# Retuned pacing of the embedding-row gathers on the Pool queue and of the TensorE warm-up before the first tile

A Trainium2 kernel in raw Bass, reviewed for correctness before it was run.

## The reference

~~~python
import numpy as np
import jax
import jax.numpy as jnp
def _softmax(x, axis=-1):
    return jax.nn.softmax(x, axis=axis)
def _gelu(x):
    return jax.nn.gelu(x, approximate=True)
def _silu(x):
    return jax.nn.silu(x)
def _sigmoid(x):
    return jax.nn.sigmoid(x)
def _layernorm(x, axis=-1, eps=1e-05):
    m = jnp.mean(x, axis=axis, keepdims=True)
    v = jnp.var(x, axis=axis, keepdims=True)
    return (x - m) / jnp.sqrt(v + eps)
def _scatter_add(tgt, idx, src, axis=0):
    return tgt.at[idx].add(src)
def _segment_sum(src, seg, n):
    return jax.ops.segment_sum(src, seg, n)
kernel_name = 'mk_dlrm_tower_d1_rec_r8_af9abd'
def setup_inputs(seed: int=0):
    np.random.seed(seed)
    _w = jnp.asarray
    def _rec_inputs():
        import jax
        import jax.numpy as jnp
        _tk = jax.random.key(seed)
        dense_ctx = jax.random.normal(jax.random.fold_in(_tk, 190), (512, 16), jnp.float32)
        ids = jnp.stack([jax.random.randint(jax.random.fold_in(_tk, 200 + f), (512,), 0, v, jnp.int32) for f, v in enumerate([125000, 1000, 1250, 12500, 1250, 1000, 125000, 1250, 1000, 1000, 1000, 12500, 125000, 12500, 1250, 125000, 12500, 1250, 1250, 125000, 1250, 1250, 12500, 1000, 12500, 125000, 1250, 125000, 12500, 125000, 125000, 1250, 1000, 125000, 1000, 125000, 12500, 1250, 12500])], axis=1)
        tbl_0 = 0.05 * jax.random.normal(jax.random.fold_in(_tk, 500 + 0), (125000, 16), jnp.float32)
        tbl_1 = 0.05 * jax.random.normal(jax.random.fold_in(_tk, 500 + 1), (1000, 16), jnp.float32)
        tbl_2 = 0.05 * jax.random.normal(jax.random.fold_in(_tk, 500 + 2), (1250, 16), jnp.float32)
        tbl_3 = 0.05 * jax.random.normal(jax.random.fold_in(_tk, 500 + 3), (12500, 16), jnp.float32)
        tbl_4 = 0.05 * jax.random.normal(jax.random.fold_in(_tk, 500 + 4), (1250, 16), jnp.float32)
        tbl_5 = 0.05 * jax.random.normal(jax.random.fold_in(_tk, 500 + 5), (1000, 16), jnp.float32)
        tbl_6 = 0.05 * jax.random.normal(jax.random.fold_in(_tk, 500 + 6), (125000, 16), jnp.float32)
        tbl_7 = 0.05 * jax.random.normal(jax.random.fold_in(_tk, 500 + 7), (1250, 16), jnp.float32)
        tbl_8 = 0.05 * jax.random.normal(jax.random.fold_in(_tk, 500 + 8), (1000, 16), jnp.float32)
        tbl_9 = 0.05 * jax.random.normal(jax.random.fold_in(_tk, 500 + 9), (1000, 16), jnp.float32)
        tbl_10 = 0.05 * jax.random.normal(jax.random.fold_in(_tk, 500 + 10), (1000, 16), jnp.float32)
        tbl_11 = 0.05 * jax.random.normal(jax.random.fold_in(_tk, 500 + 11), (12500, 16), jnp.float32)
        tbl_12 = 0.05 * jax.random.normal(jax.random.fold_in(_tk, 500 + 12), (125000, 16), jnp.float32)
        tbl_13 = 0.05 * jax.random.normal(jax.random.fold_in(_tk, 500 + 13), (12500, 16), jnp.float32)
        tbl_14 = 0.05 * jax.random.normal(jax.random.fold_in(_tk, 500 + 14), (1250, 16), jnp.float32)
        tbl_15 = 0.05 * jax.random.normal(jax.random.fold_in(_tk, 500 + 15), (125000, 16), jnp.float32)
        tbl_16 = 0.05 * jax.random.normal(jax.random.fold_in(_tk, 500 + 16), (12500, 16), jnp.float32)
        tbl_17 = 0.05 * jax.random.normal(jax.random.fold_in(_tk, 500 + 17), (1250, 16), jnp.float32)
        tbl_18 = 0.05 * jax.random.normal(jax.random.fold_in(_tk, 500 + 18), (1250, 16), jnp.float32)
        tbl_19 = 0.05 * jax.random.normal(jax.random.fold_in(_tk, 500 + 19), (125000, 16), jnp.float32)
        tbl_20 = 0.05 * jax.random.normal(jax.random.fold_in(_tk, 500 + 20), (1250, 16), jnp.float32)
        tbl_21 = 0.05 * jax.random.normal(jax.random.fold_in(_tk, 500 + 21), (1250, 16), jnp.float32)
        tbl_22 = 0.05 * jax.random.normal(jax.random.fold_in(_tk, 500 + 22), (12500, 16), jnp.float32)
        tbl_23 = 0.05 * jax.random.normal(jax.random.fold_in(_tk, 500 + 23), (1000, 16), jnp.float32)
        tbl_24 = 0.05 * jax.random.normal(jax.random.fold_in(_tk, 500 + 24), (12500, 16), jnp.float32)
        tbl_25 = 0.05 * jax.random.normal(jax.random.fold_in(_tk, 500 + 25), (125000, 16), jnp.float32)
        tbl_26 = 0.05 * jax.random.normal(jax.random.fold_in(_tk, 500 + 26), (1250, 16), jnp.float32)
        tbl_27 = 0.05 * jax.random.normal(jax.random.fold_in(_tk, 500 + 27), (125000, 16), jnp.float32)
        tbl_28 = 0.05 * jax.random.normal(jax.random.fold_in(_tk, 500 + 28), (12500, 16), jnp.float32)
        tbl_29 = 0.05 * jax.random.normal(jax.random.fold_in(_tk, 500 + 29), (125000, 16), jnp.float32)
        tbl_30 = 0.05 * jax.random.normal(jax.random.fold_in(_tk, 500 + 30), (125000, 16), jnp.float32)
        tbl_31 = 0.05 * jax.random.normal(jax.random.fold_in(_tk, 500 + 31), (1250, 16), jnp.float32)
        tbl_32 = 0.05 * jax.random.normal(jax.random.fold_in(_tk, 500 + 32), (1000, 16), jnp.float32)
        tbl_33 = 0.05 * jax.random.normal(jax.random.fold_in(_tk, 500 + 33), (125000, 16), jnp.float32)
        tbl_34 = 0.05 * jax.random.normal(jax.random.fold_in(_tk, 500 + 34), (1000, 16), jnp.float32)
        tbl_35 = 0.05 * jax.random.normal(jax.random.fold_in(_tk, 500 + 35), (125000, 16), jnp.float32)
        tbl_36 = 0.05 * jax.random.normal(jax.random.fold_in(_tk, 500 + 36), (12500, 16), jnp.float32)
        tbl_37 = 0.05 * jax.random.normal(jax.random.fold_in(_tk, 500 + 37), (1250, 16), jnp.float32)
        tbl_38 = 0.05 * jax.random.normal(jax.random.fold_in(_tk, 500 + 38), (12500, 16), jnp.float32)
        _rk = jax.random.fold_in(_tk, 7)
        W_top1 = 0.0606339 * jax.random.normal(jax.random.fold_in(_tk, 801), (272, 512), jnp.float32)
        W_top2 = 0.0441942 * jax.random.normal(jax.random.fold_in(_tk, 802), (512, 256), jnp.float32)
        W_top3 = 0.0625 * jax.random.normal(jax.random.fold_in(_tk, 803), (256, 1), jnp.float32)
        b_top1 = jnp.zeros((512,), jnp.float32)
        b_top2 = jnp.zeros((256,), jnp.float32)
        return (dense_ctx, ids, tbl_0, tbl_1, tbl_2, tbl_3, tbl_4, tbl_5, tbl_6, tbl_7, tbl_8, tbl_9, tbl_10, tbl_11, tbl_12, tbl_13, tbl_14, tbl_15, tbl_16, tbl_17, tbl_18, tbl_19, tbl_20, tbl_21, tbl_22, tbl_23, tbl_24, tbl_25, tbl_26, tbl_27, tbl_28, tbl_29, tbl_30, tbl_31, tbl_32, tbl_33, tbl_34, tbl_35, tbl_36, tbl_37, tbl_38, W_top1, b_top1, W_top2, b_top2, W_top3)
    dense_ctx, ids, tbl_0, tbl_1, tbl_2, tbl_3, tbl_4, tbl_5, tbl_6, tbl_7, tbl_8, tbl_9, tbl_10, tbl_11, tbl_12, tbl_13, tbl_14, tbl_15, tbl_16, tbl_17, tbl_18, tbl_19, tbl_20, tbl_21, tbl_22, tbl_23, tbl_24, tbl_25, tbl_26, tbl_27, tbl_28, tbl_29, tbl_30, tbl_31, tbl_32, tbl_33, tbl_34, tbl_35, tbl_36, tbl_37, tbl_38, W_top1, b_top1, W_top2, b_top2, W_top3 = _rec_inputs()
    def _L0_rec_setup():
        import jax, jax.numpy as jnp
        import numpy as np
        B, M0, D = (256, 39, 16)
        CIN_SIZE = [128, 128]
        def _cin(inputs, weights):
            X0 = inputs
            Xi = inputs
            res = []
            for W in weights:
                mi = Xi.shape[1]
                z = jnp.einsum('bmd,bnd->bdmn', X0, Xi)
                z = z.reshape(z.shape[0], z.shape[1], M0 * mi)
                Xi = jnp.einsum('bdp,po->bod', z, W)
                res.append(Xi)
            res = jnp.concatenate(res, axis=1)
            return jnp.sum(res, axis=-1)
        key = jax.random.key(seed)
        k1, k2, k3 = jax.random.split(key, 3)
        inputs = jax.random.normal(k1, (B, M0, D), dtype=jnp.float32)
        W0 = jax.random.normal(k2, (M0 * M0, CIN_SIZE[0]), dtype=jnp.float32) * 0.05
        W1 = jax.random.normal(k3, (M0 * CIN_SIZE[0], CIN_SIZE[1]), dtype=jnp.float32) * 0.05
        return {'inputs': inputs, 'W0': W0, 'W1': W1}
    _L0_rec_all = _L0_rec_setup()
    _L0_rec_in = {k: v for k, v in _L0_rec_all.items() if k in ('W0', 'W1')}
    del _L0_rec_all
    return {'dense_ctx': dense_ctx, 'ids': ids, 'tbl_0': tbl_0, 'tbl_1': tbl_1, 'tbl_2': tbl_2, 'tbl_3': tbl_3, 'tbl_4': tbl_4, 'tbl_5': tbl_5, 'tbl_6': tbl_6, 'tbl_7': tbl_7, 'tbl_8': tbl_8, 'tbl_9': tbl_9, 'tbl_10': tbl_10, 'tbl_11': tbl_11, 'tbl_12': tbl_12, 'tbl_13': tbl_13, 'tbl_14': tbl_14, 'tbl_15': tbl_15, 'tbl_16': tbl_16, 'tbl_17': tbl_17, 'tbl_18': tbl_18, 'tbl_19': tbl_19, 'tbl_20': tbl_20, 'tbl_21': tbl_21, 'tbl_22': tbl_22, 'tbl_23': tbl_23, 'tbl_24': tbl_24, 'tbl_25': tbl_25, 'tbl_26': tbl_26, 'tbl_27': tbl_27, 'tbl_28': tbl_28, 'tbl_29': tbl_29, 'tbl_30': tbl_30, 'tbl_31': tbl_31, 'tbl_32': tbl_32, 'tbl_33': tbl_33, 'tbl_34': tbl_34, 'tbl_35': tbl_35, 'tbl_36': tbl_36, 'tbl_37': tbl_37, 'tbl_38': tbl_38, 'W_top1': W_top1, 'b_top1': b_top1, 'W_top2': W_top2, 'b_top2': b_top2, 'W_top3': W_top3, 'L0_rec_W0': _L0_rec_in['W0'], 'L0_rec_W1': _L0_rec_in['W1']}
def reference(dense_ctx, ids, tbl_0, tbl_1, tbl_2, tbl_3, tbl_4, tbl_5, tbl_6, tbl_7, tbl_8, tbl_9, tbl_10, tbl_11, tbl_12, tbl_13, tbl_14, tbl_15, tbl_16, tbl_17, tbl_18, tbl_19, tbl_20, tbl_21, tbl_22, tbl_23, tbl_24, tbl_25, tbl_26, tbl_27, tbl_28, tbl_29, tbl_30, tbl_31, tbl_32, tbl_33, tbl_34, tbl_35, tbl_36, tbl_37, tbl_38, W_top1, b_top1, W_top2, b_top2, W_top3, L0_rec_W0, L0_rec_W1):
    import jax
    import jax.numpy as jnp
    def _L0_rec_ref(inputs, W0, W1):
        import jax, jax.numpy as jnp
        import numpy as np
        B, M0, D = (256, 39, 16)
        CIN_SIZE = [128, 128]
        def _cin(inputs, weights):
            X0 = inputs
            Xi = inputs
            res = []
            for W in weights:
                mi = Xi.shape[1]
                z = jnp.einsum('bmd,bnd->bdmn', X0, Xi)
                z = z.reshape(z.shape[0], z.shape[1], M0 * mi)
                Xi = jnp.einsum('bdp,po->bod', z, W)
                res.append(Xi)
            res = jnp.concatenate(res, axis=1)
            return jnp.sum(res, axis=-1)
        return _cin(inputs, [W0, W1])
    e = jnp.stack([tbl_0[ids[:, 0]], tbl_1[ids[:, 1]], tbl_2[ids[:, 2]], tbl_3[ids[:, 3]], tbl_4[ids[:, 4]], tbl_5[ids[:, 5]], tbl_6[ids[:, 6]], tbl_7[ids[:, 7]], tbl_8[ids[:, 8]], tbl_9[ids[:, 9]], tbl_10[ids[:, 10]], tbl_11[ids[:, 11]], tbl_12[ids[:, 12]], tbl_13[ids[:, 13]], tbl_14[ids[:, 14]], tbl_15[ids[:, 15]], tbl_16[ids[:, 16]], tbl_17[ids[:, 17]], tbl_18[ids[:, 18]], tbl_19[ids[:, 19]], tbl_20[ids[:, 20]], tbl_21[ids[:, 21]], tbl_22[ids[:, 22]], tbl_23[ids[:, 23]], tbl_24[ids[:, 24]], tbl_25[ids[:, 25]], tbl_26[ids[:, 26]], tbl_27[ids[:, 27]], tbl_28[ids[:, 28]], tbl_29[ids[:, 29]], tbl_30[ids[:, 30]], tbl_31[ids[:, 31]], tbl_32[ids[:, 32]], tbl_33[ids[:, 33]], tbl_34[ids[:, 34]], tbl_35[ids[:, 35]], tbl_36[ids[:, 36]], tbl_37[ids[:, 37]], tbl_38[ids[:, 38]]], axis=1)
    z = _L0_rec_ref(e, L0_rec_W0, L0_rec_W1)
    z = z.reshape(z.shape[0], -1)
    h = jnp.concatenate([z, dense_ctx], axis=1)
    h = jnp.maximum(h @ W_top1 + b_top1, 0.0)
    h = jnp.maximum(h @ W_top2 + b_top2, 0.0)
    y = h @ W_top3
    return y
_drawn_inputs = setup_inputs
def setup_inputs(seed=0):
    import zlib
    import numpy as np
    out = dict(_drawn_inputs(seed))
    spreads = {'b_top1': (0.0, 0.1), 'b_top2': (0.0, 0.1)}
    factors = {'tbl_0': 4.9,
     'tbl_1': 5.508,
     'tbl_2': 4.817,
     'tbl_3': 5.348,
     'tbl_4': 5.027,
     'tbl_5': 5.236,
     'tbl_6': 4.787,
     'tbl_7': 4.918,
     'tbl_8': 5.182,
     'tbl_9': 4.957,
     'tbl_10': 5.194,
     'tbl_11': 5.165,
     'tbl_12': 4.914,
     'tbl_13': 4.776,
     'tbl_14': 4.804,
     'tbl_15': 5.017,
     'tbl_16': 5.134,
     'tbl_17': 5.082,
     'tbl_18': 5.493,
     'tbl_19': 4.99,
     'tbl_20': 5.172,
     'tbl_21': 5.072,
     'tbl_22': 4.901,
     'tbl_23': 5.013,
     'tbl_24': 4.666,
     'tbl_25': 4.574,
     'tbl_26': 5.014,
     'tbl_27': 5.602,
     'tbl_28': 4.717,
     'tbl_29': 5.041,
     'tbl_30': 5.289,
     'tbl_31': 4.656,
     'tbl_32': 5.084,
     'tbl_33': 5.211,
     'tbl_34': 5.181,
     'tbl_35': 5.153,
     'tbl_36': 4.887,
     'tbl_37': 4.9,
     'tbl_38': 5.241,
     'L0_rec_W1': 5.421}
    for name, (base, spread) in spreads.items():
        noise = np.random.default_rng([zlib.crc32(name.encode()), seed]).standard_normal(out[name].shape)
        drawn = base * np.exp(spread * noise) if base else spread * noise
        out[name] = jnp.asarray(drawn.astype(out[name].dtype))
    for name, factor in factors.items():
        out[name] = (out[name] * factor).astype(out[name].dtype)
    return out
~~~

## The kernel before

This version passed the check below.

Parts that the change does not touch are left out, as marked.

~~~python
from contextlib import ExitStack
import concourse.bass as bass
import concourse.mybir as mybir
import numpy as np
F = 39
D = 16
B = 512
O = 128
P = 128
TILES = B // P
PARTS = 3
R = PARTS * F
PAIRS = F * (F + 1) // 2
PT = 7
REST_T = PT - 1
REST_LO = slice(64, 64 + F)
SELECTS = 3
BASES = ((0, 5, 10, 13, 20), (0, 14, 3, 16, 21), (0, 8, 12, 14, 17))
CHAIN = (1, 3, 0, 2, 4)
LEAD = 2
CH = 512
CB = CH // D
CPT = P // CB
CHUNKS = TILES * CPT
SUBS = CH // P
SB = P // D
GW = F + 1
STEPS = CHUNKS * PT
SPT = CPT * PT
LAG = 5
B_RING = 2
DIRECT = [[1, 3, 5], [], [], []]
WHOLE = 3
Z_LAG = 2
Z_RING = 6
F_RING = 3
RING = LAG + 2
assert RING == PT
LOOK_P = 125
LOOK_CUT = 112
LOOK_MAX = 1250
LOOKS = [19, 19, 8, 8]
LOOK_SPLIT = 9
HALF_B = 5
IDS_GROUP = 4
CUTS = [[19, 34], [26, 33], [22, 31], [22, 31]]
FREE_FIRST = 8
WARM = (6, 3, 2)
BETWEEN, BETWEEN_FROM = 2, 13
PACED_FROM = 26
PACE = (7, 8)
W1_PIECES = 3
COPY_XI = PT - 1 + LAG
TURN_XI = COPY_XI + 2
G_AT = [TURN_XI + 2, TURN_XI + 5]
GPC = len(G_AT)
GS = SUBS // GPC
HB = SB // 2
FILL_A = 4
FILL_B = 3
EMBED_AT = [10, SPT + 2]
SPLIT_AT = [[], [8, 14, 19], [9, 16, 22], [9, 16, 22]]
LINE_AT = [[1, 2, 3], [10, 16, 21], [11, 18, 24], [11, 18, 24]]
X_AT = [[], [21, 22], [23, 24], [23, 24]]
A_AT = [0, 24, 25, 25]
B_AT = [0, 25, 26, 26]
S2_AT = SPT - PT + G_AT[-1] + 1
S2_STEPS = [SPT - 2] * (TILES - 2) + [16]
TOP_AT = [64, 92, 113, 120, 121]
MLP_AT = STEPS + LAG
ZS_AT = [112, 114]
HID1, HID2, DC = 512, 256, 16
H1T, H2T = HID1 // P, HID2 // P
CTX_CHUNK = 6
CTX_AT = 9 * PT
CTX_ROWS = 96
XJ = 2
LAST = MLP_AT + 2 * (H1T + H2T)
def direct(s):
    return s % PT in DIRECT[s // (CPT * PT)]
SPLITS = [sum(not direct(q) for q in range(s)) for s in range(STEPS)]
DIRECT_STEPS = [s for s in range(STEPS) if direct(s)]
def chunk_at(s, offset):
    i, rest = divmod(s - offset, PT)
    return i if rest == 0 and 0 <= i < CHUNKS else None
def build(nc, ids, row_numbers, small_tables, tables, order, dense_t, w0_pair, w0_mirror, w1,
          wt1, bt1, wt2, bt2, wt3, select, ident_half, ident16, ident32, lines, out):
    f32, bf16, f16, f32r, i32, u8 = (mybir.dt.float32, mybir.dt.bfloat16, mybir.dt.float16, mybir.dt.float32r,
                                     mybir.dt.int32, mybir.dt.uint8)
    ACT, ALU = mybir.ActivationFunctionType, mybir.AluOpType
    rows_of = [tables[f].shape[0] for f in order]
    small = sum(n <= LOOK_MAX for n in rows_of)
    assert LOOK_MAX <= 2048
    blocks_of = [n // LOOK_P for n in rows_of[:small]]
    classes = []
    for n in range(small):
        if classes and blocks_of[n] == blocks_of[classes[-1][0]]:
            classes[-1] = (classes[-1][0], n + 1)
        else:
            classes.append((n, n + 1))
    class_blocks = [blocks_of[lo] for lo, hi in classes]
    assert LOOKS[0] == LOOKS[1] == small and max(LOOKS[2:]) <= min(LOOK_SPLIT, classes[0][1])
    look_banks = [(0, LOOK_SPLIT), (LOOK_SPLIT, small)]
    ids_groups = [[(lo, min(lo + IDS_GROUP, n)) for lo in range(0, n, IDS_GROUP)] for n in LOOKS]
    ids_jobs = [(t, j) for j in range(2) for t in range(2)] + [(t, j) for t in range(2) for j in range(2, len(ids_groups[0]))]
    ids_jobs += [(t, j) for t in range(2, TILES) for j in range(len(ids_groups[t]))]
    ids_done = [4, 2 * len(ids_groups[0]), len(ids_jobs)]
    groups = [list(zip([0] + cuts, cuts + [F])) for cuts in CUTS]
    looks = [((0, 1), *classes[0]), ((0, 1), *classes[1])]
    late = tuple(t for t in range(2, TILES) if LOOKS[t])
    if late:
        assert all(LOOKS[t] == LOOKS[late[0]] for t in late)
        looks.append((late, 0, LOOKS[late[0]]))
    look_class = [0, 1, 0][:len(looks)]
    embeds = [sum(len(banks) for banks in ((0, 0), (0, 0), *((0,) if LOOKS[q] else () for q in range(2, TILES)))[:t + 1])
              for t in range(TILES)]
    look_blocks = [class_blocks[k] for k in look_class]
    first_match = [sum(look_blocks[:j]) for j in range(len(looks) + 1)]
    split_no = {}
    for bt in range(TILES):
        for k in range(len(groups[bt])):
            split_no[bt, k] = len(split_no)
    ctx = ExitStack()
    with ctx:
        def sb(name, shape, dt=f32):
            return ctx.enter_context(nc.sbuf_tensor(name, shape, dt))
        def bank(name):
            return ctx.enter_context(nc.psum_tensor(name, [P, 512], f32))
        def sem(name):
            return ctx.enter_context(nc.semaphore(name))
# ... lines 131 to 173 left out
        GATE = [0, 3 * P, B]
# ... lines 175 to 210 left out
        one_hot = [[mem[0:LOOK_P].bitcast(bf16).rearrange("p (t n b) -> p t n b", t=len(ts), b=P)
                    for mem in one_hot_mem[k]] for k, (ts, lo, hi) in enumerate(looks)]
        b_bank = [bank(f"b_bank{j}") for j in range(B_RING)]
        l1_bank = [bank(f"l1_bank{j}") for j in range(2)]
        turn_bank = bank("turn_bank")
        g_bank = ctx.enter_context(nc.psum_tensor("g_bank", [P, 2, 512], f32))
        g_banks = [g_bank[:, h, :] for h in range(2)]
        s2_bank = bank("s2_bank")
        turn_banks = [turn_bank[:], g_banks[1], l1_bank[1][:], b_bank[1][:]]
        ids_banks = [turn_bank[:], g_banks[1], g_banks[0], s2_bank[:]]
        looked_banks = [[b[:] for b in b_bank], [b[:] for b in l1_bank], [g_banks[0]], [s2_bank[:]]]
        ids_in = sem("ids_in")
        turner_in = sem("turner_in")
# ... lines 224 to 229 left out
        matched = sem("matched")
        looked_up = sem("looked_up")
        embedded = sem("embedded")
        consts_in = sem("consts_in")
        w0_in = sem("w0_in")
        w1_in = sem("w1_in")
        mlp_in = sem("mlp_in")
        gathered = {key: sem(f"gathered{key[0]}_{key[1]}") for key in split_no}
        ctx_zeroed = sem("ctx_zeroed")
        ctx_in = sem("ctx_in")
        ctx_rounded = sem("ctx_rounded")
        ctx_split = sem("ctx_split")
        zero_src = sem("zero_src")
        rest1 = sem("rest1")
        rest2 = sem("rest2")
        kept = sem("kept")
        turn_filled = [sem(f"turn_filled{k}") for k in range(4)]
        turn_taken = [sem(f"turn_taken{k}") for k in range(4)]
        chunk0_taken = sem("chunk0_taken")
        lined = sem("lined")
        line_out = [sem(f"line_out{j}") for j in range(TILES)]
        w0_summed = sem("w0_summed")
        w0_rounded = sem("w0_rounded")
        w0_split = sem("w0_split")
        zeroed = sem("zeroed")
        ones_set = sem("ones_set")
        selected = sem("selected")
        product = sem("product")
        rounded = sem("rounded")
        remainder = sem("remainder")
        l1_used = sem("l1_used")
        xi_copied = sem("xi_copied")
        xi_turned = sem("xi_turned")
        xit_copied = sem("xit_copied")
        diag_in = [sem(f"diag_in{j}") for j in range(2)]
        g_summed = sem("g_summed")
        g_copied = sem("g_copied")
        s2_done = sem("s2_done")
        z_copied = sem("z_copied")
        top_rounded = sem("top_rounded")
        top_split = sem("top_split")
        zs_rounded = sem("zs_rounded")
        zs_split = sem("zs_split")
        h1_rounded = sem("h1_rounded")
        h1_split = sem("h1_split")
        mlp_mm = sem("mlp_mm")
        mlp_act = sem("mlp_act")
        y_copied = sem("y_copied")
        y_out = sem("y_out")
        block = ctx.enter_context(nc.Block())
        fills = [[("x", 0, 0)], [("x", 0, 1)], [("a", 0, 0)], [("b", 0, 0)]]
        for s in range(STEPS):
            bt, v = divmod(s, SPT)
            if bt + 1 < TILES:
                for k, at in enumerate(X_AT[bt + 1]):
                    if v == at:
                        fills[0].append(("x", bt + 1, k))
            if (i := chunk_at(s, FILL_B)) is not None and (i + 1) % CPT:
                fills[0].append(("b", i + 1, 0))
            if (i := chunk_at(s, FILL_A)) is not None and (i + 1) % CPT:
                fills[0].append(("a", i + 1, 0))
            if bt + 1 < TILES and v == A_AT[bt + 1]:
                fills[0].append(("a", CPT * (bt + 1), 0))
            if bt + 1 < TILES and v == B_AT[bt + 1]:
                fills[0].append(("b", CPT * (bt + 1), 0))
        fill = {job: (k, n) for k, jobs in enumerate(fills) for n, job in enumerate(jobs)}
        def after(sems, *job):
            k, n = fill[job]
            return sems[k], n + 1
        def turn_bank_of(*job):
            return turn_banks[fill[job][0]]
        line_pieces = [sum(len(groups[b]) for b in range(t)) for t in range(TILES + 1)]
        MLP_MM = H1T + H2T + 1
        mlp_bank = [*b_bank, l1_bank[0], s2_bank, *b_bank]
        @block.gpsimd
        def _(pool):
            pool.wait_ge(ids_in, 16)
            sent = 0
            for bt in range(TILES):
                if bt >= 2:
                    pool.wait_ge(*after(turn_filled, "x", bt - 2, XJ - 1))
                    pool.wait_ge(lined, line_pieces[bt - 1])
                for k, (lo, hi) in enumerate(groups[bt]):
                    for n in range(max(lo, LOOKS[bt]), hi):
                        if bt == 0 and sent >= FREE_FIRST:
                            pool.wait_ge(looked_up, sent - FREE_FIRST + 1)
                        if bt and sent < PACED_FROM:
                            pool.wait_ge(looked_up, BETWEEN * (sent - BETWEEN_FROM))
                        if bt and sent >= PACED_FROM:
                            pool.wait_ge(l1_used, (sent - PACED_FROM) * PACE[0] // PACE[1] + 1)
                        nc.gpsimd.indirect_dma_start(
                            feat[:, bt % 2, n * D:(n + 1) * D], None, tables[order[n]],
                            bass.IndirectOffsetOnAxis(ids_sb[:, bt, n:n + 1], 0)
                        ).then_inc(gathered[bt, k], 16)
                        sent += 1
        @block.sync
        def _(sp):
            def bring_table(k):
                for lo, hi in ((0, LOOK_CUT), (LOOK_CUT, LOOK_P)):
                    sp.dma_start(table[k][lo:hi, 0, :], small_tables[k][lo:hi, :]).then_inc(table_in[k], 16)
            sp.dma_start(ids_sb[:], ids).then_inc(ids_in, 16)
            sp.dma_start(id_half[:], ident_half).then_inc(turner_in, 16)
            sp.dma_start(numbers[:], row_numbers).then_inc(numbers_in, 16)
            bring_table(0)
            for k in range(1, len(classes)):
                bring_table(k)
            sp.dma_start(id16[:], ident16).then_inc(consts_in, 16)
            sp.dma_start(id32[:], ident32).then_inc(consts_in, 16)
            sp.dma_start(sel[:], select).then_inc(consts_in, 16)
            sp.dma_start(w0p[:], w0_pair.rearrange("t p o -> p t o")).then_inc(w0_in, 16)
            sp.dma_start(w0m, w0_mirror.rearrange("t p o -> p t o")).then_inc(w0_in, 16)
            def spread_lines(bt):
                sp.wait_ge(lined, line_pieces[bt + 1])
                sp.dma_start(lines[bt], line[:, bt % 2, :, :]).then_inc(line_out[bt], 16)
                sp.wait_ge(line_out[bt], 16)
                if bt >= 2:
                    sp.wait_ge(g_summed, CPT * GPC * (bt - 1))
                for b in range(SB):
                    sp.dma_start(diag[b * D:(b + 1) * D, bt % 2, :, b % HB, :],
                                 lines[bt, b::SB].rearrange("r d m -> d r m")).then_inc(diag_in[bt % 2], 16)
            sp.wait_ge(zeroed, 4)
            sp.wait_ge(ones_set, 1)
            for i in range(CHUNKS):
                if i:
                    sp.wait_ge(l1_used, PT * (i - 1) + 1)
                if i % CPT == 0:
                    spread_lines(i // CPT)
                if i == CTX_CHUNK:
                    sp.wait_ge(ctx_zeroed, 1)
                    for lo in range(0, CTX_ROWS, 32):
                        sp.dma_start(ctx_whole[lo:lo + DC, 0, :], dense_t).then_inc(ctx_in, 16)
                        sp.dma_start(ctx_whole[lo:lo + DC, 1, :], wt1[2 * P:2 * P + DC, :]).then_inc(ctx_in, 16)
                if i < W1_PIECES:
                    if i == 0:
                        sp.wait_ge(looked_up, first_match[-1])
                    m = slice(i * F // W1_PIECES, (i + 1) * F // W1_PIECES)
                    sp.dma_start(w1_sb[:, m, :], w1.rearrange("(m n) o -> n m o", n=O)[:, m, :]).then_inc(w1_in, 16)
                if i == W1_PIECES:
                    sp.dma_start(wt1_sb[:], wt1[0:2 * P, :].rearrange("(k p) h -> p k h", p=P)).then_inc(mlp_in, 16)
                    sp.dma_start(wt2_sb[:], wt2.rearrange("(k p) h -> p k h", p=P)).then_inc(mlp_in, 16)
                    sp.dma_start(wt3_sb[:], wt3).then_inc(mlp_in, 16)
                    sp.dma_start(bt1_sb[:], bt1).then_inc(mlp_in, 16)
                    sp.dma_start(bt2_sb[:], bt2).then_inc(mlp_in, 16)
            sp.wait_ge(y_copied, 2)
            sp.dma_start(out.rearrange("b o -> o b"), y_sb[:]).then_inc(y_out, 16)
            sp.wait_ge(y_out, 16)
        @block.scalar
        def _(act):
            def take_x(bt, k, first=0, signal=None):
                end = CB if signal else P
                act.wait_ge(*after(turn_filled, "x", bt, k))
                nc.scalar.activation(
                    xs[:, bt % 2, first:end, k * D // XJ:(k + 1) * D // XJ],
                    turn_bank_of("x", bt, k)[0:R, :].bitcast(bf16).rearrange("p (d b) -> p b d", b=P)[:, first:end, :],
                    ACT.Copy).then_inc(signal or turn_taken[fill["x", bt, k][0]], 1)
            def take_factor(name, i):
                act.wait_ge(*after(turn_filled, name, i, 0))
                if i >= F_RING:
                    act.wait_ge(product, PT * (i - F_RING + 1))
                k = fill[name, i, 0][0]
                nc.scalar.activation(factors[:, i % F_RING, "ab".index(name), :], turn_banks[k],
                                     ACT.Copy).then_inc(turn_taken[k], 1)
            def keep_line(bt, k):
                lo, hi = groups[bt][k]
                if bt >= 2:
                    act.wait_ge(line_out[bt - 2], 16)
                act.wait_ge(rest1, split_no[bt, k] + 1)
                nc.scalar.activation(line[:, bt % 2, :, lo:hi],
                                     feat[:, bt % 2, lo * D:hi * D].rearrange("p (m d) -> p d m", d=D),
# ... lines 399 to 412 left out
            def embed(t):
                if t < 2:
                    act.wait_ge(looked_up, first_match[2])
                    banks = look_banks
                else:
                    act.wait_ge(looked_up, first_match[-1])
                    banks = [(0, LOOKS[t])]
                    act.wait_ge(*after(turn_filled, "x", t - 2, XJ - 1))
# ... lines 421 to 427 left out
            def keep_top(bt, k):
                lo, hi = groups[bt][k]
                if lo < LOOKS[bt]:
                    act.wait_ge(embedded, embeds[bt])
                if hi > LOOKS[bt]:
                    act.wait_ge(gathered[bt, k], 16 * (hi - max(lo, LOOKS[bt])))
                if bt:
                    act.wait_ge(*after(turn_filled, "x", bt - 1, XJ - 1))
                nc.scalar.activation(parts[:, :, 0, lo:hi], feat_top[:, bt % 2, lo:hi, :, 1].rearrange("p m d -> p d m"),
                                     ACT.Copy).then_inc(kept, 1)
            def keep_next(bt, k):
                lo, hi = groups[bt][k]
                act.wait_ge(rest1, split_no[bt, k] + 1)
                nc.scalar.activation(parts[:, :, 1, lo:hi], rest_top[:, lo:hi, :, 1].rearrange("p m d -> p d m"),
                                     ACT.Copy).then_inc(kept, 1)
# ... lines 443 to 466 left out
            keep_next(0, 0)
            for k in range(1, len(groups[0])):
                if k == len(groups[0]) - 1:
                    embed(1)
                keep_top(0, k)
# ... lines 472 to 475 left out
            def round_z(s):
# ... lines 477 to 480 left out
                if s >= RING:
                    act.wait_ge(l1_used, s - RING + 1)
                nc.scalar.activation(z_hi[:, s % RING, :], z[:, at, :], ACT.Copy).then_inc(rounded, 1)
            def take_g(j):
# ... lines 485 to 493 left out
            def take_xi(i):
                act.wait_ge(l1_used, PT * (i + 1))
                if i:
                    act.wait_ge(xi_turned, i)
# ... lines 498 to 512 left out
            for s in range(LAST):
# ... lines 514 to 536 left out
                for j, (at, part) in enumerate(zip(ZS_AT, (z1, z2))):
                    if s == at:
                        act.wait_ge(z_copied, 2 * (TILES - 2) + 1 + j)
                        act.wait_ge(l1_used, STEPS - PT + 1 + j)
                        nc.scalar.activation(zs_hi[j], part[:, 0:early], ACT.Copy).then_inc(zs_rounded, 1)
                if s == TOP_AT[3]:
                    act.wait_ge(l1_used, STEPS - PT + 4)
                    nc.scalar.activation(wt2_hi, wt2_sb[:], ACT.Copy).then_inc(top_rounded, 1)
                for r, at in enumerate(G_AT):
# ... lines 546 to 563 left out
                if s >= MLP_AT and (s - MLP_AT) % 2 == 0 and (s - MLP_AT) // 2 < H1T + H2T:
                    k = (s - MLP_AT) // 2
                    if k == 0:
                        act.wait_ge(l1_used, STEPS)
                    relu(0, k)
                    if k < H1T:
# ... lines 570 to 574 left out
        def _(dve):
            def rest_hi(bt, k):
                lo, hi = groups[bt][k]
                cols = slice(lo * D, hi * D)
                if lo < LOOKS[bt]:
                    dve.wait_ge(embedded, embeds[bt])
                if hi > LOOKS[bt]:
                    dve.wait_ge(gathered[bt, k], 16 * (hi - max(lo, LOOKS[bt])))
                if bt:
                    dve.wait_ge(rest2, split_no[bt - 1, len(groups[bt - 1]) - 1] + 1)
                    dve.wait_ge(kept, 2 * split_no[bt, 0])
                top = feat_top[:, bt % 2, lo:hi, :, 1].rearrange("p m d -> p (m d)")
                nc.vector.tensor_sub(rest[:, cols], feat[:, bt % 2, cols], top).then_inc(rest1, 1)
            def rest_mid(bt, k):
                lo, hi = groups[bt][k]
                dve.wait_ge(rest1, split_no[bt, k] + 1)
                if bt:
                    dve.wait_ge(*after(turn_filled, "x", bt - 1, XJ - 1))
                nc.vector.tensor_sub(parts[:, :, 2, lo:hi],
                                     rest[:, lo * D:hi * D].rearrange("p (m d) -> p d m", d=D),
                                     rest_top[:, lo:hi, :, 1].rearrange("p m d -> p d m")).then_inc(rest2, 1)
            nc.vector.memset(z1[:, 0:SB * GW], 0.0).then_inc(zero_src, 1)
            nc.vector.memset(line[:, :, :, F:GW], 1.0).then_inc(ones_set, 1)
            def match(k, first, end):
                t, lo, hi = looks[k]
                first_number = sum(class_blocks[:look_class[k]])
                for c in range(first, end):
                    if c == 0:
                        dve.wait_ge(ids_taken, ids_done[k])
                    if k == 2 and c == 0:
                        dve.wait_ge(looked_up, first_match[1])
                    if c >= match_ring[k]:
                        dve.wait_ge(looked_up, first_match[k] + c - match_ring[k] + 1)
                    nc.vector.tensor_scalar(one_hot[k][c % match_ring[k]].rearrange("p t n b -> p (t n b)"),
                                            ids16[k].rearrange("p t n b -> p (t n b)"),
# ... lines 610 to 628 left out
            split_w0()
            for k in range(len(groups[0])):
                rest_hi(0, k)
                rest_mid(0, k)
# ... lines 633 to 639 left out
            dve.wait_ge(*after(turn_filled, "b", 0, 0))
            nc.vector.tensor_copy(factors[:, 0, 1, :], b_bank[1][:]).then_inc(turn_taken[3], 1)
            def multiply(s):
                i, u = divmod(s, PT)
                if direct(s):
                    number = s - SPLITS[s]
                    if number >= WHOLE:
                        dve.wait_ge(l1_used, DIRECT_STEPS[number - WHOLE] + 1)
                    target = direct_z[:, number % WHOLE, :]
                else:
# ... lines 650 to 659 left out
                else:
                    dve.wait_ge(selected, SELECTS * i + j + 1)
                    other = b_bank[(SELECTS * i + j) % B_RING][:]
                nc.vector.tensor_tensor(target, one, other, ALU.mult).then_inc(product, 1)
            def rest_z(s):
# ... lines 665 to 667 left out
                if s >= RING:
                    dve.wait_ge(l1_used, s - RING + 1)
                low, rows = (z_lo, slice(0, P)) if s % PT != REST_T else (z_hi, REST_LO)
                nc.vector.tensor_sub(low[rows, s % RING, :], z[rows, SPLITS[s] % Z_RING, :],
# ... lines 672 to 680 left out
            for s in range(LAST):
                bt, v = divmod(s, SPT)
                if s == 0:
                    dve.wait_ge(looked_up, first_match[-1])
                if s < STEPS:
                    multiply(s)
# ... lines 687 to 703 left out
                for j, at in enumerate(TOP_AT[1:3]):
                    if s == at:
                        dve.wait_ge(top_rounded, 1)
                        if j:
                            dve.wait_ge(l1_used, STEPS - PT + 3)
                        nc.vector.tensor_sub(wt1_lo[j], wt1_sb[:, j, :], wt1_hi[:, j, :].bitcast(f32)).then_inc(top_split, 1)
                if s == TOP_AT[4]:
                    dve.wait_ge(top_rounded, 2)
                    dve.wait_ge(l1_used, STEPS - PT + 5)
                    nc.vector.tensor_sub(wt2_lo, wt2_sb[:], wt2_hi.bitcast(f32)).then_inc(top_split, 1)
                for j, (at, part) in enumerate(zip(ZS_AT, (z1, z2))):
# ... lines 715 to 733 left out
        def _(pe):
# ... lines 735 to 744 left out
            def look_up(k, first, end):
                ts, lo, hi = looks[k]
                for c in range(first, end):
                    pe.wait_ge(matched, first_match[k] + c + 1)
                    for j, t in enumerate(ts):
                        banks = look_banks if t < 2 else [(0, LOOKS[t])]
                        for n in range(lo, hi):
# ... lines 752 to 758 left out
                            opened.add((t, bank))
                    last.then_inc(looked_up, 1)
            def turn_free(*job):
                k, n = fill[job]
                if n:
                    pe.wait_ge(turn_taken[k], n)
            def turn_x(bt, k):
                turn_free("x", bt, k)
                if k == 0:
                    pe.wait_ge(rest2, split_no[bt, len(groups[bt]) - 1] + 1)
                    pe.wait_ge(kept, 2 * (split_no[bt, len(groups[bt]) - 1] + 1))
                bank16 = turn_bank_of("x", bt, k).bitcast(bf16)
                for j in range(D // XJ):
# ... lines 772 to 790 left out
            def select(i, j):
# ... lines 792 to 797 left out
                elif q == 1:
                    pe.wait_ge(*after(turn_taken, "b", 0, 0))
                nc.tensor.matmul(b_bank[q % B_RING][:], sel[:, j, :], columns(*divmod(i, CPT)),
                                 start=True, stop=True).then_inc(selected, 1)
            def layer1(s):
# ... lines 803 to 812 left out
                if direct(s):
                    nc.tensor.matmul(bank[:], w0p[:, t, :], direct_z[:, (s - SPLITS[s]) % WHOLE, :],
                                     start=u == 0, stop=False).then_inc(l1_used, 1)
                elif u == REST_T:
                    nc.tensor.matmul(bank[:], w0_rest[:], z_hi[:, t, :], start=False, stop=True).then_inc(l1_used, 1)
                else:
                    nc.tensor.matmul(bank[:], w0_hi[:, t, :], z_hi[:, t, :], start=u == 0, stop=False)
                    nc.tensor.matmul(bank[:], w0_hi[:, t, :], z_lo[:, t, :], start=False, stop=False)
                    nc.tensor.matmul(bank[:], w0_lo[:, t, :], z_hi[:, t, :],
                                     start=False, stop=False).then_inc(l1_used, 1)
            def turn_xi(i):
                pe.wait_ge(xi_copied, i + 1)
# ... lines 825 to 867 left out
                for j in range(2):
                    nc.tensor.matmul(o, wt1_hi[:, j, h], zs_hi[j], start=False, stop=False)
                    nc.tensor.matmul(o, wt1_hi[:, j, h], zs_lo[j], start=False, stop=False)
                    last = nc.tensor.matmul(o, wt1_lo[j][:, h], zs_hi[j], start=False, stop=j == 1)
                last.then_inc(mlp_mm, 1)
            def split_mlp2(k):
                o = mlp_bank[H1T + k][:, 0:early]
                h = slice(k * P, (k + 1) * P)
                for kk in range(H1T):
                    if k == 0:
                        if kk == 0:
                            pe.wait_ge(top_split, 3)
                        pe.wait_ge(h1_split, kk + 1)
                    nc.tensor.matmul(o, wt2_hi[:, kk, h], h1_hi[kk], start=kk == 0, stop=False)
                    nc.tensor.matmul(o, wt2_hi[:, kk, h], h1_lo[kk], start=False, stop=False)
                    last = nc.tensor.matmul(o, wt2_lo[:, kk, h], h1_hi[kk], start=False, stop=kk == H1T - 1)
                last.then_inc(mlp_mm, 1)
            def mlp1(m, k, first=True, second=True):
                lo, hi = GATE[m:m + 2]
                o = mlp_bank[k][:, 0:hi - lo]
                h = slice(k * P, (k + 1) * P)
                if first:
                    if m:
                        pe.wait_ge(mlp_act, (H1T + H2T))
                    nc.tensor.matmul(o, wt1c_sb[:, h], dt_sb[:, lo:hi], start=True, stop=False)
                    nc.tensor.matmul(o, wt1_sb[:, 0, h], z1[:, lo:hi], start=False, stop=False)
                if second:
                    nc.tensor.matmul(o, wt1_sb[:, 1, h], z2[:, lo:hi], start=False, stop=True).then_inc(mlp_mm, 1)
            def mlp2(m, k):
                lo, hi = GATE[m:m + 2]
                for kk in range(H1T):
                    if k == 0:
                        pe.wait_ge(mlp_act, (H1T + H2T) * m + kk + 1)
                    last = nc.tensor.matmul(mlp_bank[H1T + k][:, 0:hi - lo], wt2_sb[:, kk, k * P:(k + 1) * P],
                                            h1[:, kk, lo:hi], start=kk == 0, stop=kk == H1T - 1)
                last.then_inc(mlp_mm, 1)
            def mlp3(m):
                lo, hi = GATE[m:m + 2]
                if m:
                    pe.wait_ge(y_copied, 1)
                for k in range(H2T):
                    pe.wait_ge(mlp_act, (H1T + H2T) * m + H1T + k + 1)
                    last = nc.tensor.matmul(l1_bank[1][0:1, lo:hi], wt3_sb[:, k:k + 1], h2[:, k, lo:hi],
                                            start=k == 0, stop=k == H2T - 1)
                last.then_inc(mlp_mm, 1)
            def keep_warm(n, bank):
                for _ in range(n):
                    nc.tensor.matmul(bank[:], sel[:, 0, :], sel[:, 0:4, :].rearrange("p q c -> p (q c)"),
                                     start=True, stop=True)
            opened = set()
            pe.wait_ge(turner_in, 16)
            pe.wait_ge(ids_cast, 1)
            for job in range(8):
                turn_ids(job)
            pe.wait_ge(table_split, 1)
            look_up(0, 0, 2)
            for job in range(8, ids_done[1]):
                turn_ids(job)
            look_up(0, 2, look_blocks[0])
            middle = (ids_done[1] + len(ids_jobs) + 1) // 2
            for job in range(ids_done[1], middle):
                turn_ids(job)
            pe.wait_ge(table_split, 2)
            look_up(1, 0, 3)
            for job in range(middle, len(ids_jobs)):
                turn_ids(job)
            look_up(1, 3, HALF_B)
            pe.wait_ge(table_split, 3)
            look_up(1, HALF_B, look_blocks[1])
            pe.wait_ge(ids_taken, len(ids_jobs))
            if late:
                look_up(2, 0, look_blocks[2])
            pe.wait_ge(consts_in, 48)
            pe.wait_ge(embedded, embeds[0])
            keep_warm(WARM[0], b_bank[0])
            pe.wait_ge(rest2, split_no[0, len(groups[0]) - 2] + 1)
            keep_warm(WARM[1], b_bank[0])
            for k in range(XJ):
                turn_x(0, k)
            pe.wait_ge(embedded, embeds[1])
            fill_factor("a", 0)
            fill_factor("b", 0)
            select(0, 0)
            for s in range(LAST):
                bt, v = divmod(s, SPT)
                i, u = divmod(s + LEAD, PT)
                if i < CHUNKS and u in (0, 2, 4):
                    select(i, u // 2)
                if bt + 1 < TILES:
                    for k, at in enumerate(X_AT[bt + 1]):
                        if v == at:
                            turn_x(bt + 1, k)
                if (i := chunk_at(s, TURN_XI)) is not None:
                    turn_xi(i)
                for r, at in enumerate(G_AT):
                    if (i := chunk_at(s, at)) is not None:
                        g_block(GPC * i + r)
                tile, k = divmod(s - S2_AT, SPT)
                if 0 <= tile < TILES - 1 and k < S2_STEPS[tile]:
                    layer2(tile, F * k // S2_STEPS[tile], F * (k + 1) // S2_STEPS[tile])
                if (i := chunk_at(s, FILL_B)) is not None and (i + 1) % CPT:
                    fill_factor("b", i + 1)
                if (i := chunk_at(s, FILL_A)) is not None and (i + 1) % CPT:
                    fill_factor("a", i + 1)
                if s < LAG:
                    keep_warm(WARM[2], l1_bank[0])
                if LAG <= s < STEPS + LAG:
                    layer1(s - LAG)
                if bt + 1 < TILES and v == A_AT[bt + 1]:
                    fill_factor("a", CPT * (bt + 1))
                if bt + 1 < TILES and v == B_AT[bt + 1]:
                    fill_factor("b", CPT * (bt + 1))
                if s >= MLP_AT and (s - MLP_AT) % 2 == 0 and (s - MLP_AT) // 2 < H1T + H2T:
                    k = (s - MLP_AT) // 2
                    if k == 0:
                        pe.wait_ge(mlp_in, 16 * 5)
                        pe.wait_ge(ctx_split, 2)
                        pe.wait_ge(top_split, 2)
                        pe.wait_ge(zs_split, 2)
                    if k < H1T:
                        split_mlp1(k)
                    else:
                        split_mlp2(k - H1T)
            mlp3(0)
            layer2(TILES - 1, 0, F)
            pe.wait_ge(z_copied, 2 * TILES - 1)
            for k in range(3):
                mlp1(1, k, second=False)
            pe.wait_ge(z_copied, 2 * TILES)
            for k in range(3):
                mlp1(1, k, first=False)
            for k in range(3, H1T):
                mlp1(1, k)
            for k in range(H2T):
                mlp2(1, k)
            mlp3(1)
def _factors():
    rows = [None] * P
    base_at = [list(range(F)), [*range(F, REST_LO.start), *range(REST_LO.stop, P)], list(range(REST_LO.start, REST_LO.stop))]
    second = np.zeros(P, bool)
    for k, base in enumerate(BASES):
        for n, p in zip(range(F), base_at[k]):
            rows[p] = [(n + x) % F for x in base]
            second[p] = k == 1
    for n, p in zip(range(0, F, 4), base_at[1][F:]):
        rows[p] = [(n + x) % F for x in CHAIN]
    factors = np.full((SELECTS + 2, P), -1)
    pairs = np.full((PT, P, 2), -1)
    seen = set()
    for p in range(P):
        if rows[p] is None:
            continue
# ... lines 1020 to 1040 left out
def kernel(**inputs):
# ... lines 1042 to 1085 left out
    aps = {k: nc.dram_tensor(k, v.shape, mybir.dt.from_np(v.dtype), kind="ExternalInput").ap()
# ... lines 1087 to 1089 left out
    lines = nc.dram_tensor("lines", (TILES, P, D, GW), mybir.dt.float32, kind="Internal").ap()
    out = nc.dram_tensor("y", (B, 1), mybir.dt.float32, kind="ExternalOutput").ap()
# ... lines 1092 to 1095 left out
~~~

## The change

The change lets more of tile 1's indirect gathers go out as soon as the one-hot lookups allow, capping that wait at the total lookup count, and then paces the rest at one gather per layer-1 step. It also ties TensorE's warm-up to the arrival of the last gathered piece of tile 0. Two bursts of four dummy matmuls run when three and then four of that piece's five rows have arrived, so the array is still warm when the first turns begin.

~~~diff
--- before.py
+++ after.py
@@ -44,12 +44,11 @@
 HALF_B = 5
 IDS_GROUP = 4
 CUTS = [[19, 34], [26, 33], [22, 31], [22, 31]]
 FREE_FIRST = 8
-WARM = (6, 3, 2)
+WARM = (4, 4, 2)
 BETWEEN, BETWEEN_FROM = 2, 13
-PACED_FROM = 26
-PACE = (7, 8)
+PACED_FROM = 33
 W1_PIECES = 3
 COPY_XI = PT - 1 + LAG
 TURN_XI = COPY_XI + 2
 G_AT = [TURN_XI + 2, TURN_XI + 5]
@@ -313,11 +312,11 @@
                     for n in range(max(lo, LOOKS[bt]), hi):
                         if bt == 0 and sent >= FREE_FIRST:
                             pool.wait_ge(looked_up, sent - FREE_FIRST + 1)
                         if bt and sent < PACED_FROM:
-                            pool.wait_ge(looked_up, BETWEEN * (sent - BETWEEN_FROM))
+                            pool.wait_ge(looked_up, min(BETWEEN * (sent - BETWEEN_FROM), first_match[-1]))
                         if bt and sent >= PACED_FROM:
-                            pool.wait_ge(l1_used, (sent - PACED_FROM) * PACE[0] // PACE[1] + 1)
+                            pool.wait_ge(l1_used, sent - PACED_FROM + 1)
                         nc.gpsimd.indirect_dma_start(
                             feat[:, bt % 2, n * D:(n + 1) * D], None, tables[order[n]],
                             bass.IndirectOffsetOnAxis(ids_sb[:, bt, n:n + 1], 0)
                         ).then_inc(gathered[bt, k], 16)
@@ -939,10 +938,12 @@
                 look_up(2, 0, look_blocks[2])
             pe.wait_ge(consts_in, 48)
             pe.wait_ge(embedded, embeds[0])
             keep_warm(WARM[0], b_bank[0])
-            pe.wait_ge(rest2, split_no[0, len(groups[0]) - 2] + 1)
-            keep_warm(WARM[1], b_bank[0])
+            last_piece = len(groups[0]) - 1
+            for k in (2, 1):
+                pe.wait_ge(gathered[0, last_piece], 16 * (F - groups[0][last_piece][0] - k))
+                keep_warm(WARM[1], b_bank[0])
             for k in range(XJ):
                 turn_x(0, k)
             pe.wait_ge(embedded, embeds[1])
             fill_factor("a", 0)
~~~

## The check

The check is the build for the chip, then a run in the instruction-level simulator with its race detector on. The run must end, and the outputs must be finite and agree with the reference within bounds. The ways it can end:

A. it passes
B. a data race: two accesses to the same memory (SBUF, PSUM or DRAM) that nothing orders, a PSUM bank conflict among them
C. a semaphore race: a wait that different increments can meet, or an increment or clear that is not ordered with a wait and can change what the wait sees
D. deadlock or hang: instructions wait on each other for ever, whether the build finds the cycle, the simulator stops, or the run times out
E. NaN or inf turns up in an output or on the way
F. wrong values: finite, but they differ from the reference by more than the check allows
G. a read of memory that was never written or still holds another tile's data, or an access out of bounds
H. the build refuses the kernel: no space, an operand or instruction that the hardware rules do not allow, or a check of the builder such as low-precision accumulation
I. the chip stops the program with an error

## The review, before the run

**Pool waits on `looked_up`.** There are eight tables of 1000 rows (8 blocks) and eleven of 1250 rows (10 blocks). This makes `look_blocks` [8, 10, 8] and `first_match` [0, 8, 18, 26]. Tile 0 sends 20 gathers (n = 19..38), and its largest wait is 19 - 8 + 1 = 12. Tile 1 sends numbers 20..39. For 20..26 the wait runs from 14 to 26, and 27..32 are capped at 26 by `min(..., first_match[-1])`. Without the cap, number 27 would already ask for 28 and hang; with it every value is reached.

**Pool waits on `l1_used`.**
- Tile 1 asks for 1..7, tile 2 for 8..38 and tile 3 for 39..69.
- The tightest case is tile 3's last piece, numbers 94..101, which needs 69. That increment comes from `layer1(68)`, at TensorE trip 73.
- The piece is consumed at trip 56 + 22 = 78 by `SPLIT_AT[3]`.
- The two earlier pieces need 52 (trip 56) and 61 (trip 65), against consumers at trips 65 and 72.
- Tile 2 needs 21, 30 and 38, at trips 25, 34 and 42, against consumers at 37, 44 and 50.
- No cycle appears.

**`feat` overwritten.** Tile 1 writes the second half of `feat` for the first time, so its earlier issue overwrites no earlier tile. Tiles 2 and 3 keep `pool.wait_ge(*after(turn_filled, "x", bt - 2, XJ - 1))` and the `lined` wait. The columns from `embed` (0..18 in tiles 0 and 1, 0..7 in tiles 2 and 3) and from the gathers (19..38 and 8..38) are disjoint. The allocation lines are not shown, so aliasing of `feat` cannot be fully excluded. An alias with lookup memory would be covered by looked_up >= 26 for numbers 26..32.

**Removed `rest2` wait.** `turn_x(0, 0)` still waits for `rest2` and `kept` over every piece, so the transposes lose no ordering. The warm-up writes only `b_bank[0]`. Its earlier reader is `embed(0)`, covered by `pe.wait_ge(embedded, embeds[0])`. The later `select(0, 0)` is on the same engine with `start=True`. No bank race was found.

**New TensorE waits on `gathered[0, 2]`.** This place deserves the least trust. The last piece is (34, 39), so five gathers each do `.then_inc(gathered[bt, k], 16)` on one semaphore, up to 80. The new line is `pe.wait_ge(gathered[0, last_piece], 16 * (F - groups[0][last_piece][0] - k))`. It waits for 16 * 3 = 48 and then 16 * 4 = 64.

The Pool engine does not wait for one gather before issuing the next. The `looked_up` waits concern TensorE and are all met by this point, since TensorE has finished every lookup. All five gathers can therefore be in flight together.

The Trainium skill's page on DMA says that up to 16 engines finish independently and that an intermediate count with several transfers in flight does not identify which have landed. The value 48 can be made of increments from any of the five gathers, and so can 64. Only 80 is unambiguous.

The other visible waits on `gathered` ask for the full `16 * (hi - max(lo, LOOKS[bt]))`. The visible `consts_in` and `mlp_in` waits also ask for their totals, and `line_out` has one semaphore per tile.

The data is safe, because the two waits gate only dummy matmuls whose result is overwritten. A detector that judges waits by the increments able to satisfy them would still object. The change passes only if gathers on one Pool queue are taken to complete in order, or if a wait without a data dependency is exempt. No line of the kernel establishes either.

**Deadlock at the new waits.** All five gathers need `looked_up` of at most 12, and TensorE has already issued 26. The waits end.

**Numerics, shapes, build.** The arithmetic that reaches the output is unchanged. The key `(0, 2)` exists in `gathered`, and the warm-up matmul shapes are those already in use.

Chances: A 0.28, B 0.03, C 0.62, D 0.03, E 0.005, F 0.01, G 0.01, H 0.01, I 0.005.
Forecast: C

## The result

The version failed with a semaphore race.

~~~text
SemaphoreRace: PE (I-2818) waits for semaphore $118 gathered0_2 >= 48, which can be met by Pool (I-108) (incremented it to 16), Pool (I-112) (incremented it to 32), Pool (I-116) (incremented it to 48) and also by Pool (I-116) (incremented it to 48), Pool (I-120) (incremented it to 64), Pool (I-124) (incremented it to 80): on hardware the wait may pass after either.
~~~

## The repair

A later version passed the same check. Against the failing version:

~~~diff
--- before.py
+++ after.py
@@ -37,35 +37,35 @@
 RING = LAG + 2
 assert RING == PT
 LOOK_P = 125
 LOOK_CUT = 112
 LOOK_MAX = 1250
 LOOKS = [19, 19, 8, 8]
 LOOK_SPLIT = 9
 HALF_B = 5
 IDS_GROUP = 4
-CUTS = [[19, 34], [26, 33], [22, 31], [22, 31]]
+CUTS = [[19, 33, 37], [26, 33], [22, 31], [22, 31]]
 FREE_FIRST = 8
-WARM = (4, 4, 2)
+WARM = (3, 8, 2)
 BETWEEN, BETWEEN_FROM = 2, 13
 PACED_FROM = 33
 W1_PIECES = 3
 COPY_XI = PT - 1 + LAG
 TURN_XI = COPY_XI + 2
 G_AT = [TURN_XI + 2, TURN_XI + 5]
 GPC = len(G_AT)
 GS = SUBS // GPC
 HB = SB // 2
 FILL_A = 4
 FILL_B = 3
 EMBED_AT = [10, SPT + 2]
 SPLIT_AT = [[], [8, 14, 19], [9, 16, 22], [9, 16, 22]]
-LINE_AT = [[1, 2, 3], [10, 16, 21], [11, 18, 24], [11, 18, 24]]
+LINE_AT = [[1, 2, 3, 4], [10, 16, 21], [11, 18, 24], [11, 18, 24]]
 X_AT = [[], [21, 22], [23, 24], [23, 24]]
 A_AT = [0, 24, 25, 25]
 B_AT = [0, 25, 26, 26]
 S2_AT = SPT - PT + G_AT[-1] + 1
 S2_STEPS = [SPT - 2] * (TILES - 2) + [16]
 TOP_AT = [64, 92, 113, 120, 121]
 MLP_AT = STEPS + LAG
 ZS_AT = [112, 114]
 HID1, HID2, DC = 512, 256, 16
@@ -933,22 +933,21 @@
             look_up(1, 3, HALF_B)
             pe.wait_ge(table_split, 3)
             look_up(1, HALF_B, look_blocks[1])
             pe.wait_ge(ids_taken, len(ids_jobs))
             if late:
                 look_up(2, 0, look_blocks[2])
             pe.wait_ge(consts_in, 48)
             pe.wait_ge(embedded, embeds[0])
             keep_warm(WARM[0], b_bank[0])
-            last_piece = len(groups[0]) - 1
-            for k in (2, 1):
-                pe.wait_ge(gathered[0, last_piece], 16 * (F - groups[0][last_piece][0] - k))
-                keep_warm(WARM[1], b_bank[0])
+            lo, hi = groups[0][-2]
+            pe.wait_ge(gathered[0, len(groups[0]) - 2], 16 * (hi - lo))
+            keep_warm(WARM[1], b_bank[0])
             for k in range(XJ):
                 turn_x(0, k)
             pe.wait_ge(embedded, embeds[1])
             fill_factor("a", 0)
             fill_factor("b", 0)
             select(0, 0)
             for s in range(LAST):
                 bt, v = divmod(s, SPT)
                 i, u = divmod(s + LEAD, PT)
~~~

## Which parts matter

Each of these was run through the same check:

- only the part of the repair at lines 46 to 48 (from `CUTS = [[19, 34], [26, 33], [22, 31], [22, 31]]`) of the failing version: failed with a semaphore race, as before
- only the part of the repair at lines 62 to 62 (from `LINE_AT = [[1, 2, 3], [10, 16, 21], [11, 18, 24], [11, 18, 24]]`) of the failing version: was refused by the build ("IndexError: list index out of range /   line 1093, in kernel: build(nc, tables=tables, small_tables=small_tables, order=order, lines=lines, out=out, **aps) /   line 375, in build: @block.scalar")
- only the part of the repair at lines 942 to 945 (from `last_piece = len(groups[0]) - 1`) of the failing version: passed the check

## Why

**The fault.** The change replaced one TensorE wait on `rest2` with two waits on a DMA semaphore:

`pe.wait_ge(gathered[0, last_piece], 16 * (F - groups[0][last_piece][0] - k))`

With `CUTS[0] = [19, 34]`, tile 0's pieces are (0, 19), (19, 34) and (34, 39), so `last_piece` is 2. The loop `for k in (2, 1)` therefore waits on `gathered[0, 2]` for 16 * (39 - 34 - 2) = 48, and then for 16 * (39 - 34 - 1) = 64.

Piece 2 holds five gathers, n = 34..38. Each ends in `.then_inc(gathered[bt, k], 16)`, so the semaphore's total is 80. For `bt == 0`, the waits shown before these gathers are one on `ids_in` at the start and one on `looked_up` in front of each of the five. None of the five waits for an earlier gather's completion, so all five may be in flight together.

**The message.** It names five Pool instructions that raise `gathered0_2` to 16, 32, 48, 64 and 80. These are the piece's five gathers. It lists two sets of three increments, I-108, I-112, I-116 and I-116, I-120, I-124, and each set adds up to 48. Nothing decides which set comes first, so the wait can pass after either. A wait for 80 would need all five and would have one meaning.

The wait for 64 has the same defect, since any four of the five gathers supply it. The message names only the first wait.

The removed line also waited for an intermediate value, `rest2 >= split_no[0, 1] + 1`, and the version before passed with it. In the code shown, `rest2` is raised by one at a time by Vector instructions in program order. That gives an intermediate count one meaning.

**The repair.**

- **Wait lines (942 to 945).** These remove the fault, and alone they passed the check. Under the old cuts, `groups[0][-2]` is (19, 34), and the wait becomes `gathered[0, 1] >= 16 * 15 = 240`. That is the full total of that semaphore. This is a cure, because the wait now requires every gather of the piece to have landed.
- **`CUTS` and `WARM` (46 to 48).** Alone these failed again with a semaphore race. The text of that second message is not printed. By arithmetic, the last piece becomes (37, 39) with a total of 32, and the old loop waits on `gathered[0, 3]` for 0 and then for 16. The value 16 can come from either of two gathers. In the whole repair these lines set when the warm-up fires: the piece waited for is (33, 37), total 64.
- **`LINE_AT` (62).** Alone this was refused with an `IndexError`, since tile 0 then lists four entries for three pieces. It accompanies the fourth piece and has nothing to do with the race.

The pacing edits, `PACED_FROM = 33` and the `min(..., first_match[-1])` cap, stay in the run that passed with the wait lines alone. They are not involved.

**Not settled.** Whether the wait for 64 would be reported by itself is not run. Whether the new cuts and new wait pass without the `LINE_AT` entry is not run either.

## On a chip

By the code, harm to the output is unlikely: the two waits gate only `keep_warm` matmuls into `b_bank[0]`, and `turn_x(0, 0)` still waits for `rest2` and `kept` over every piece. The ambiguity itself is real on the chip. The Trainium skill's page on DMA says transfers sharing a semaphore can fill each other's counts, so the warm-up could start at a different moment than planned; no run on a chip is shown.

## The review in hindsight

The forecast was right. The step that decided it was counting the increments behind the new wait: "five gathers each do `.then_inc(gathered[bt, k], 16)` on one semaphore, up to 80", set against waits for 48 and 64. It then checked that nothing orders the gathers among themselves, and concluded that "The value 48 can be made of increments from any of the five gathers". The message says the same with two explicit sets.

It also kept apart two questions that are easily merged: whether any data is at risk, and whether the wait has one meaning. It found the data safe and still forecast the race.

It left two ways to pass open: in-order completion on one Pool queue, and an exemption for waits without a data dependency. The failing run closed both for this checker.

One comparison was left unmade. The removed `rest2` wait was also for an intermediate value, but on a semaphore that one engine raises in order. That contrast would have shown why the old line was allowed and the new one was not.

## What to carry to other kernels

When several DMAs in flight increment one semaphore, wait only for the sum of all of them; a smaller value does not say which have landed. When a wait moves from a compute engine's semaphore to a DMA's, recheck every intermediate count, because one in-order engine gives such a count a meaning and several DMAs do not. The check objects even when the wait gates only dummy work. To react part-way through a batch, split it into pieces with a semaphore each and wait for one piece's full total, as the repair does.
